# A change to a kernel

A Trainium2 kernel in Tile. Each change is traced through the code before it is run; then its result is given, and at the end why.

## The reference

~~~python
import numpy as np
import jax
import jax.numpy as jnp
def _softmax(x, axis=-1):
    return jax.nn.softmax(x, axis=axis)
def _gelu(x):
    return jax.nn.gelu(x, approximate=True)
def _silu(x):
    return jax.nn.silu(x)
def _sigmoid(x):
    return jax.nn.sigmoid(x)
def _layernorm(x, axis=-1, eps=1e-05):
    m = jnp.mean(x, axis=axis, keepdims=True)
    v = jnp.var(x, axis=axis, keepdims=True)
    return (x - m) / jnp.sqrt(v + eps)
def _scatter_add(tgt, idx, src, axis=0):
    return tgt.at[idx].add(src)
def _segment_sum(src, seg, n):
    return jax.ops.segment_sum(src, seg, n)
kernel_name = 'mk_cond_resid_d2_seqx_r4_6ac99e'
def setup_inputs(seed: int=0):
    np.random.seed(seed)
    _w = jnp.asarray
    def _rec_inputs():
        import jax
        import jax.numpy as jnp
        _rk = jax.random.key(seed)
        x = -0.000125 + 0.9999 * jax.random.normal(jax.random.fold_in(_rk, 1), (16, 256, 256), jnp.float32)
        _lenS = 256 - jax.random.randint(jax.random.fold_in(_rk, 7), (16,), 0, max(1, 256 // 4) + 1, jnp.int32)
        _lenS2 = 256 - jax.random.randint(jax.random.fold_in(_rk, 8), (16,), 0, max(1, 256 // 4) + 1, jnp.int32)
        cond_1024 = jax.random.uniform(jax.random.fold_in(_rk, 11), (16, 256), jnp.float32, 0.0, 0.999927)
        return (x, cond_1024)
    x, cond_1024 = _rec_inputs()
    def _L0_cond_setup():
        import jax, jax.numpy as jnp
        import numpy as np
        DT = 0.001
        key = jax.random.key(seed)
        k1, k2 = jax.random.split(key)
        inputs = jax.random.normal(k1, (16, 512, 256), dtype=jnp.float32)
        initial_state = jax.random.uniform(k2, (16, 256), dtype=jnp.float32)
        return {'inputs': inputs, 'initial_state': initial_state}
    _L0_cond_all = _L0_cond_setup()
    _L0_cond_in = {k: v for k, v in _L0_cond_all.items() if k in ()}
    del _L0_cond_all
    def _L1_cond_setup():
        import jax, jax.numpy as jnp
        import numpy as np
        D, HS, HE, E, K = (256, 512, 256, 8, 2)
        B, T = (4, 256)
        N_SHARED = 1
        key = jax.random.key(seed)
        ks = jax.random.split(key, 9)
        g = lambda k, shape, s: jax.random.normal(k, shape, jnp.float32) * s
        return {'x': g(ks[0], (B, T, D), 1.0), 't_emb': g(ks[1], (B, D), 1.0), 'router_W': g(ks[2], (2 * D, E), 0.01), 'router_bias': jnp.zeros((E,), jnp.float32), 'w1': g(ks[3], (D, HS), 0.02), 'w3': g(ks[4], (D, HS), 0.02), 'w2': g(ks[5], (HS, D), 0.02), 'W1e': g(ks[6], (E, D, HE), 0.02), 'W2e': g(ks[7], (E, HE, D), 0.02)}
    _L1_cond_all = _L1_cond_setup()
    _L1_cond_in = {k: v for k, v in _L1_cond_all.items() if k in ('router_W', 'router_bias', 'w1', 'w3', 'w2', 'W1e', 'W2e')}
    del _L1_cond_all
    return {'x': x, 'cond_1024': cond_1024, 'L1_cond_router_W': _L1_cond_in['router_W'], 'L1_cond_router_bias': _L1_cond_in['router_bias'], 'L1_cond_w1': _L1_cond_in['w1'], 'L1_cond_w3': _L1_cond_in['w3'], 'L1_cond_w2': _L1_cond_in['w2'], 'L1_cond_W1e': _L1_cond_in['W1e'], 'L1_cond_W2e': _L1_cond_in['W2e']}
def reference(x, cond_1024, L1_cond_router_W, L1_cond_router_bias, L1_cond_w1, L1_cond_w3, L1_cond_w2, L1_cond_W1e, L1_cond_W2e):
    import jax
    import jax.numpy as jnp
    def _L0_cond_ref(inputs, initial_state):
        import jax, jax.numpy as jnp
        import numpy as np
        DT = 0.001
        rates = jax.nn.relu(inputs) * DT
        c = initial_state[:, None, :] + jnp.cumsum(rates, axis=1)
        fl = jnp.floor(c)
        prev = jnp.concatenate([jnp.floor(initial_state)[:, None, :], fl[:, :-1, :]], axis=1)
        spikes = fl - prev
        return spikes / DT
    def _L1_cond_ref(x, t_emb, router_W, router_bias, w1, w3, w2, W1e, W2e):
        import jax, jax.numpy as jnp
        import numpy as np
        D, HS, HE, E, K = (256, 512, 256, 8, 2)
        B, T = (4, 256)
        N_SHARED = 1
        Bb, Tt, C = x.shape
        xf = x.reshape(-1, C)
        tf = jnp.broadcast_to(t_emb[:, None, :], (Bb, Tt, C)).reshape(-1, C)
        N = xf.shape[0]
        shared = jax.nn.silu(xf @ w1) * (xf @ w3) @ w2
        s = jax.nn.sigmoid((jnp.concatenate([xf, tf], axis=-1) @ router_W).astype(jnp.float32))
        sel_scores = s + router_bias
        _, topk_idx = jax.lax.top_k(sel_scores, K)
        s_sel = jnp.take_along_axis(s, topk_idx, axis=1)
        denom = s_sel.sum(axis=1, keepdims=True)
        gates = jnp.where(denom > 1e-09, s_sel / (denom + 1e-09), 1.0 / K).astype(x.dtype)
        combine = jnp.zeros((N, E), x.dtype).at[jnp.arange(N)[:, None], topk_idx].add(gates)
        h = jax.nn.gelu(jnp.einsum('nc,ech->enh', xf, W1e), approximate=False)
        y = jnp.einsum('enh,ehc->enc', h, W2e)
        routed = jnp.einsum('ne,enc->nc', combine, y)
        return ((shared + routed) / (N_SHARED + K)).reshape(Bb, Tt, C)
    x = x + _L0_cond_ref(x, cond_1024)
    x = x + _L1_cond_ref(x, cond_1024, L1_cond_router_W, L1_cond_router_bias, L1_cond_w1, L1_cond_w3, L1_cond_w2, L1_cond_W1e, L1_cond_W2e)
    return x
_drawn_inputs = setup_inputs
def setup_inputs(seed=0):
    import zlib
    import numpy as np
    out = dict(_drawn_inputs(seed))
    spreads = {'L1_cond_router_bias': (0.0, 0.646)}
    factors = {'L1_cond_router_W': 5.024, 'L1_cond_W1e': 4.891, 'L1_cond_W2e': 4.037}
    for name, (base, spread) in spreads.items():
        noise = np.random.default_rng([zlib.crc32(name.encode()), seed]).standard_normal(out[name].shape)
        drawn = base * np.exp(spread * noise) if base else spread * noise
        out[name] = jnp.asarray(drawn.astype(out[name].dtype))
    for name, factor in factors.items():
        out[name] = (out[name] * factor).astype(out[name].dtype)
    return out
~~~

## The kernel

This version passes the check below. Parts that the changes do not touch are left out, as marked.

~~~python
import itertools
from contextlib import ExitStack
import numpy as np
import concourse.bass as bass
import concourse.tile as tile
from concourse import mybir
from concourse.ap import dram_disjoint_views
from concourse.bass import ts
from concourse.masks import make_identity
from concourse._compat import with_exitstack
F32 = mybir.dt.float32
BF16 = mybir.dt.bfloat16
# ... lines 13 to 16 left out
PSUM = bass.MemoryType.PSUM
DRAM = bass.MemoryType.DRAM
PE = mybir.EngineType.PE
SP = mybir.EngineType.SP
ACT = mybir.EngineType.Activation
DVE = mybir.EngineType.DVE
POOL = mybir.EngineType.Pool
DT = 0.001
# ... lines 25 to 28 left out
P = 128
N = 512
SEG = 16
TOPK = 2
# ... lines 33 to 46 left out
):
    nc = tc.nc
    B, T, D = x.shape
    HS = w1.shape[1]
    E, _, HE = w1e.shape
    NT = B * T
    KD = D // P
    KH = HE // P
    KS = HS // P
    Q = 32
    NQ = P // Q
    NB = N // T
    J = N // P
    G = KD * NB
    NCHUNK = NT // N
    NTT = NT // P
    NSEG = T // SEG
    NBLK = NT * TOPK // P + E - 1
# ... lines 65 to 69 left out
    AT = 4
    FQ = D // NQ
    ROW = NQ * (FQ + 2)
    const = ctx.enter_context(tc.tile_pool(name="const", bufs=1))
    xin = ctx.enter_context(tc.tile_pool(name="xin", bufs=2))
    prep = ctx.enter_context(tc.tile_pool(name="prep", bufs=2))
    tmp = ctx.enter_context(tc.tile_pool(name="tmp", bufs=1))
    rt = ctx.enter_context(tc.tile_pool(name="rt", bufs=2))
    keepp = ctx.enter_context(tc.tile_pool(name="keepp", bufs=NCHUNK))
    hid = ctx.enter_context(tc.tile_pool(name="hid", bufs=2))
    blk = ctx.enter_context(tc.tile_pool(name="blk", bufs=3))
    dram = ctx.enter_context(tc.tile_pool(name="dram", bufs=1, space=DRAM))
    p_h = ctx.enter_context(tc.tile_pool(name="p_h", bufs=3, space=PSUM))
    p_t = ctx.enter_context(tc.tile_pool(name="p_t", bufs=3, space=PSUM))
    p_acc = ctx.enter_context(tc.tile_pool(name="p_acc", bufs=2, space=PSUM))
# ... lines 85 to 94 left out
    def load_x(i, pieces=(J,)):
# ... lines 96 to 203 left out
    x1s, x1ts = {}, {}
    for i in range(NCHUNK):
        x1ts[i] = keepp.tile([P, J, NQ, FQ + 2], F32, tag="x1t", name=f"x1t_{i}")
# ... lines 207 to 215 left out
    def cond_floor():
        whole = const.tile([P, KD, B], I32, name="whole")
# ... lines 218 to 237 left out
    class Spikes:
        def __init__(self, i):
            def tile(tag, dt=F32, last=T):
                return tmp.tile([P, NB, KD, last], dt, tag=tag, name=f"{tag}_{i}")
# ... lines 242 to 252 left out
        def piece(t, part):
# ... lines 254 to 267 left out
        def rate(self, part, pt):
            b, bb, k, kk = part
            nc.scalar.activation(
# ... lines 271 to 273 left out
                scale=DT,
# ... lines 275 to 304 left out
        def start(self, part):
            b0, bb, k0, kk = part
            for b in range(b0, bb):
                for k in range(k0, kk):
                    at = self.i * NB + b
# ... lines 310 to 315 left out
        def whole(self, part):
# ... lines 317 to 323 left out
        def above(self, part):
            up, ri = self.cut(self.cs, part), self.cut(self.ri, part)
            nc.vector.tensor_tensor(up, ri, up, ALU.is_gt)
        def floor(self, part):
            up, ri = self.cut(self.cs, part), self.cut(self.ri, part)
# ... lines 329 to 348 left out
    class FirstRow:
# ... lines 350 to 401 left out
        def whole(self, j):
# ... lines 403 to 427 left out
        def __init__(self, eng, ns, emit, after=(), rank=0, takes=(), table=None):
# ... lines 429 to 431 left out
    class Ring:
        def __init__(self, bufs):
            self.bufs, self.users = bufs, []
    LAG = {PE: 400, DVE: 220, ACT: 220, POOL: 250, SP: 0, None: 0}
    TABLE = 1300
    def in_order(works, clock, until):
        todo, done, table = list(works), [], [AF.Silu]
        def begin(w):
            t = clock.get(w.eng, 0)
            waits = [d for d in w.after]
            for ring, _ in w.takes:
                if len(ring.users) >= ring.bufs:
                    waits += ring.users[-ring.bufs]
            for d in waits:
                if d.end is None:
                    return None
                t = max(t, d.end + (LAG[w.eng] if d.eng != w.eng else 0))
            return t
        while any(w.end is None for w in until):
            held = any(h.end is not None and s.end is None for h, s in holds)
            ready = [
                (t, w)
                for w in todo
                if not (held and w.table == AF.Silu)
                for t in (begin(w),)
                if t is not None
            ]
            soon, w = min(ready, key=lambda r: r[0])
            _, w = max(
                ((t, v) for t, v in ready if v.eng == w.eng and t <= soon + 60),
                key=lambda r: (r[1].rank, -r[0]),
            )
            t = begin(w)
            if w.table is not None and w.table != table[0]:
                t = max(t, clock[ACT] + TABLE)
            for ring, users in w.takes:
                ring.users.append(users)
            w.at, w.end = t, t + w.ns
            table[0] = w.table or table[0]
            if w.eng is not None:
                clock[w.eng] = w.end
            todo.remove(w)
            done.append(w)
        return sorted(done, key=lambda w: w.at)
    rings = {
# ... lines 477 to 488 left out
    works = []
    def work(eng, ns, emit, after=(), rank=0, table=None, **takes):
        takes = [(rings[r], users) for r, users in takes.items()]
        w = Work(eng, ns, emit, after, rank, takes, table)
        works.append(w)
        return w
    ALL = (0, NB, 0, KD)
    added, ahead = {}, {}
    def elementwise(i, sp=None, loaded=None):
# ... lines 498 to 501 left out
        if sp is None:
# ... lines 503 to 505 left out
            first = work(None, 0, begin, [loaded] if loaded else [], r, xt=xt)
            opened = work(None, 0, on(lambda sp: sp.rate_tile()), [first], r, rates=rates)
            rated = []
            for k in range(KD):
# ... lines 510 to 514 left out
                rated.append(
# ... lines 516 to 523 left out
            if i + 2 < NCHUNK:
# ... lines 525 to 528 left out
                loads[i + 2] = work(SP, 2500, on(load), xn, r)
        else:
            made["sp"] = sp
            rates, xt, rated = [], [], []
            rings["rates"].users.append(rates)
            rings["xt"].users += [[], xt]
        tb, tc_, ta = [], [], []
        scan = work(
            DVE, 2330, on(lambda sp: (sp.scan_tiles(), sp.scan(ALL))), rated, r, tb=tb, tc=tc_
        )
        rates.append(scan)
        above, wholes = [], []
        for b in range(NB):
            row = (b, b + 1, 0, KD)
            total = work(DVE, 850, on(lambda sp, row=row: sp.sums(row)), [scan], r)
            began = []
            for k in range(KD):
                part = (b, b + 1, k, k + 1)
                began.append(work(ACT, 465, on(lambda sp, part=part: sp.start(part)), [total], r))
            whole = work(ACT, 540, on(lambda sp, row=row: sp.whole(row)), began, r)
            wholes.append(whole)
            above.append(work(DVE, 680, on(lambda sp, row=row: sp.above(row)), [whole], r))
        column = work(ACT, 110, on(lambda sp: sp.floor_tiles()), wholes, r, ta=ta)
        floor = work(DVE, 1270, on(lambda sp: sp.floor(ALL)), [*above, column], r)
        tb.append(floor)
        tc_.append(floor)
        spikes = work(DVE, 1260, on(lambda sp: sp.spikes(ALL)), [floor], r)
        ta.append(spikes)
        ahead[i] = floor
        added[i] = work(DVE, 1240, on(lambda sp: sp.add(ALL)), [spikes], r)
        xt.append(added[i])
    loads = {}
    placed = {}
    def route(n):
        group, known, upto = GROUPS[n], hots[n], upto_b[n]
        i0, jj = group[0], J * len(group)
        js = slice(i0 * J, i0 * J + jj)
# ... lines 566 to 568 left out
        def small(tag, shape=(jj, E), dt=F32, bufs=1):
            most = [JJ if d == jj else d for d in shape]
            tile = rt.tile([P, *most], dt, tag=tag, name=f"{tag}_{n}", bufs=bufs)
            return tile[tuple(slice(0, d) for d in (P, *shape))]
        def wide(a):
            return a[:, :, None].to_broadcast([P, jj, E])
        def flat(a):
            return a.rearrange("p j e -> p (j e)")
        def logits(c):
            pl = made["pl", c] = p_t.tile([P, P], F32, tag="pt", name=f"pl_{group[c]}")
            for k in range(KD):
                for j in range(J):
                    nc.tensor.matmul(
                        pl[ts(j, 32), :],
                        lhsT=rw[:, k, :],
                        rhs=x1s[group[c]][:, k, ts(j, P)],
# ... lines 585 to 587 left out
        def shift(c):
            lt = made["lt", c] = rt.tile([P, P], F32, tag="lt", name=f"lt_{group[c]}")
            nc.scalar.activation(
                lt, made.pop(("pl", c)), AF.Identity, bias=rc[:, group[c] : group[c] + 1]
            )
        def turn(c):
            if c == 0:
                made["pn"] = p_t.tile([P, jj, 32], F32, tag="pt", name=f"pn_{n}")
            pn = made["pn"][:, ts(c, J), :]
            nc.tensor.transpose(pn.rearrange("p j e -> p (j e)"), made.pop(("lt", c)), ident)
# ... lines 598 to 601 left out
        def best_places(sc, q):
# ... lines 603 to 605 left out
            nc.vector.tensor_tensor(key, sc, wide(best), ALU.is_equal)
            return key
        first_hot, second_hot = (chosen[:, q, js, :] for q in range(TOPK))
        def first_choice():
# ... lines 610 to 614 left out
            nc.vector.tensor_tensor(key, key, order[:, :jj], ALU.mult)
            key_first = small("first", (jj,), bufs=2)
            nc.vector.tensor_reduce(key_first, key, AX.X, ALU.max)
            for c, i in enumerate(group):
                nc.gpsimd.tensor_copy(
                    x1ts[i][:, :, :, FQ + 1],
                    key_first[:, ts(c, J), None].to_broadcast([P, J, NQ]),
                )
            nc.vector.tensor_tensor(first_hot, key, wide(key_first), ALU.is_equal)
        def second_choice():
            sel2 = small("sel2")
            nc.vector.scalar_tensor_tensor(
                sel2, first_hot, -BIG, made.pop("sel"), ALU.mult, ALU.add
# ... lines 628 to 630 left out
            nc.vector.tensor_tensor_scan(
                flat(run), keep_e[:, : jj * E], flat(key), 0.0, ALU.mult, ALU.add
            )
            nc.vector.scalar_tensor_tensor(second_hot, run, 1.0, key, ALU.is_equal, ALU.mult)
# ... lines 635 to 639 left out
            with nc.allow_low_precision(reason="whole numbers up to 256"):
                nc.vector.tensor_tensor_scan(
                    flat(upto), keep_js[jj], flat(known), 0.0, ALU.mult, ALU.add
# ... lines 643 to 645 left out
        def ranks():
# ... lines 647 to 661 left out
            if final_group:
                counts.append(p_t.tile([P, E], F32, tag="pt", name="pcnt"))
# ... lines 664 to 666 left out
        def rows(i, h):
            px = made[i, h] = p_t.tile([P, 2, D], F32, tag="pt", name=f"px_{i}_{h}")
            for q in range(2):
                for k in range(KD):
                    nc.tensor.transpose(
                        px[:, q, ts(k, P)], x1s[i][:, k, ts(2 * h + q, P)], ident
                    )
        def keep_rows(i, h):
            nc.scalar.copy(
                x1ts[i][:, ts(h, 2), :, :FQ],
                made.pop((i, h)).rearrange("p q (g f) -> p q g f", f=FQ),
            )
        def place():
            mine = small("mine", (TOPK, jj, E))
            nc.vector.scalar_tensor_tensor(
                mine.rearrange("p q j e -> p q (j e)"),
                flat(made.pop("pr"))[:, None].to_broadcast([P, TOPK, jj * E]),
# ... lines 684 to 686 left out
                ALU.mult,
            )
            at_i = made["at"] = small("at_i", (TOPK, jj), I32, 2)
            with nc.allow_low_precision(reason="one whole number and zeros are added"):
                nc.vector.tensor_reduce(at_i, mine, AX.X, ALU.add)
        def scatter(i, j):
            c = (i - i0) * J + j
            for q in range(TOPK):
                nc.gpsimd.indirect_dma_start(
                    out=xs_w[(i * J + j) * TOPK + q][:, :],
                    out_offset=bass.IndirectOffsetOnAxis(ap=made["at"][:, q, c : c + 1], axis=0),
                    in_=x1ts[i][:, j].rearrange("p g f -> p (g f)"),
# ... lines 699 to 701 left out
        for c, i in enumerate(group):
            pl = []
            read[i] = [work(PE, 850, lambda c=c: logits(c), [added[i]], r, pt=pl)]
            pl.append(work(ACT, 280, lambda c=c: shift(c), read[i], r))
# ... lines 706 to 709 left out
        after = [work(PE, 150 + 110 * len(group), turns, shifted, r, pt=held)]
        if final_group:
            warmed = work(ACT, 120, warm_up, [ahead[group[-1]]], r, AF.Sigmoid)
            after.append(warmed)
        score = work(ACT, 230, scores, after, r, AF.Sigmoid)
        if final_group:
            holds.append((warmed, score))
        held.append(score)
        wide_ns = 255 if jj > J else 220
        first = work(DVE, 6 * wide_ns + 70, first_choice, [score], r)
        second = work(DVE, 7 * wide_ns + 100, second_choice, [first], r)
        if not final_group:
            carried = work(ACT, 110, carry, [second], r - 5)
        if n > 0:
            second.after.append(chains[n - 1])
# ... lines 725 to 727 left out
        rank = work(PE, 250, ranks, [second], r, pt=held)
        if final_group:
            rank.takes.append((rings["pt"], []))
        placing = work(DVE, 650 if jj == J else 780, place, [rank], r)
        held.append(placing)
        done = placing
        for i in group:
            for h in range(J // 2):
                px = []
                w = work(PE, 520, lambda i=i, h=h: rows(i, h), [added[i]], r - 500, pt=px)
                kept[i, h] = work(ACT, 490, lambda i=i, h=h: keep_rows(i, h), [w], 0)
                px.append(kept[i, h])
                read[i].append(w)
# ... lines 741 to 749 left out
    thirds = []
    def wide(i):
        return 1 if i == NCHUNK - 1 else 2
    class Piece:
        work = None
        def __init__(self, chunk, kind, amount, emit, ring, **kw):
            self.chunk, self.kind, self.amount = chunk, kind, amount
            self.emit, self.ring, self.then = emit, ring, []
            self.__dict__.update(kw)
    class Then:
        work = None
        def __init__(self, eng, ns, emit):
            self.eng, self.ns, self.emit = eng, ns, emit
    def tokens_of(i, j, n):
        return final.get((i, j), x1ts[i][:, j : j + n, :, :FQ])
    def shared_hidden(i, slices):
        made = {}
        def up(u, cols, m):
            if (u, cols.start, m) == (0, 0, 0):
                hts[i] = hid.tile([P, KS, N], F32, tag="ht", name=f"hs_{i}")
            n = cols.stop - cols.start
            ph = p_h.tile([P, n], F32, tag="ph", name=f"ph_{i}_{u}_{cols.start}_{m}")
            for k in range(KD):
                nc.tensor.matmul(
                    ph,
                    lhsT=(w1_sb, w3_sb)[m][:, k, ts(u, P)],
                    rhs=x1s[i][:, k, cols],
                    start=(k == 0),
                    stop=(k == KD - 1),
                )
            made[u, cols.start, m] = ph
        def silu(u, cols):
            n = cols.stop - cols.start
            act = made[u, cols.start] = hid.tile([P, n], F32, tag="act", name=f"as_{i}_{u}_{cols.start}")
            nc.scalar.activation(act, made.pop((u, cols.start, 0)), AF.Silu)
        def gate(u, cols):
            nc.vector.tensor_tensor(
                hts[i][:, u, cols],
                made.pop((u, cols.start)),
                made.pop((u, cols.start, 1)),
                ALU.mult,
            )
        for cols in slices:
            n = (cols.stop - cols.start) / N
            for u in range(KS):
                first, second = (
                    Piece(
                        i,
                        "up",
                        n / 2,
                        lambda u=u, cols=cols, m=m: up(u, cols, m),
                        "ph",
                        opens=(u, cols.start, m) == (0, 0, 0),
                    )
                    for m in range(2)
                )
                second.then = [
                    Then(ACT, 60 + n * 440, lambda u=u, cols=cols: silu(u, cols)),
                    Then(DVE, 110 + n * 550, lambda u=u, cols=cols: gate(u, cols)),
                ]
                second.pair = first
                yield first
                yield second
    def shared_out(i):
        n = wide(i)
        pas = {}
        def part(h, q, c=None):
            if c is not None:
                pas[h] = p_acc.tile([P, D // 2], F32, tag="acc", name=f"pa_{i}_{h}_{c}")
                to, cols = pas[h], ts(c, D // 2)
            else:
                if q == 0:
                    pas[h] = p_acc.tile([P, n, D], F32, tag="acc", name=f"pa_{i}_{h}")
                to, cols = pas[h][:, q, :], slice(0, D)
            for s in range(KS):
                nc.tensor.matmul(
                    to,
                    lhsT=hts[i][:, s, ts(n * h + q, P)],
                    rhs=w2_sb[:, s, cols],
                    start=(s == 0),
# ... lines 830 to 836 stand in the diff
                THIRD,
                to,
                ALU.mult,
                ALU.add,
            )
            if c == 1:
                part_done(i, h, 1)
        def put(h):
            third = x1s[i][:, :, ts(h, n * P)]
            nc.scalar.activation(
                third, pas[h].rearrange("p q (k t) -> p (q k) t", t=n * P), AF.Copy, scale=THIRD
            )
            thirds.append((i, h * n, third))
        for h in range(J // n):
            if (i, h) == (NCHUNK - 1, J - 1):
                for c in range(2):
                    piece = Piece(
                        i, "out", 0.25, lambda h=h, c=c: part(h, 0, c), "acc", half=h // 2
                    )
                    piece.then = [Then(DVE, 330, lambda h=h, c=c: add_half(h, c))]
                    yield piece
                continue
            for q in range(n):
                piece = Piece(
                    i,
                    "out",
                    0.5,
                    lambda h=h, q=q: part(h, q),
                    "acc" if q == 0 else None,
                    half=h * n // 2,
                )
                if q == n - 1:
                    piece.then = [Then(ACT, 500, lambda h=h: put(h))]
# ... lines 870 to 875 stand in the diff
        third = third.rearrange("p q (g f) -> p q g f", f=FQ)
        nc.vector.tensor_tensor(bs, bs, third, ALU.add)
        part_done(i, j, wide(i))
    done = {t: 0 for t in range(NTT)}
    final = {}
    def part_done(i, j, n):
        for t in range(i * J + j, i * J + j + n):
            done[t] += 1
        if all(done[t] == 2 for t in range(i * J + j, i * J + j + n)):
            eng = nc.sync if i == NCHUNK - 1 else nc.gpsimd
            eng.dma_start(
                out=of[ts(i, N), :].rearrange("(j p) d -> p j d", p=P)[:, j : j + n],
                in_=final[i, j].rearrange("p j g f -> p j (g f)"),
            )
    def all_shared():
        for i in range(NCHUNK):
            if i == 0:
                out, upto = shared_out(0), T // P
                yield from shared_hidden(0, [slice(0, P), slice(P, T)])
                yield from itertools.islice(out, upto)
                yield from shared_hidden(0, [slice(T, N)])
                yield from out
                continue
            yield from shared_hidden(i, [slice(0, N)])
            if i > 1:
                yield from shared_out(i - 1)
        yield from shared_out(NCHUNK - 1)
    shared = list(all_shared())
    owed = []
    def unit(n=1, whole=True):
        while n > 0:
            while owed:
                owed.pop(0).emit()
            if not shared:
                raise StopIteration
            piece = shared.pop(0)
            piece.emit()
            owed.extend(piece.then)
            n -= piece.amount
        while whole and owed:
            owed.pop(0).emit()
    idle = p_acc.tile([P, N], F32, tag="acc", name="idle")
    def keep_busy(n):
        for _ in range(n):
            nc.tensor.matmul(idle, lhsT=busy[:, :P], rhs=busy, start=True, stop=True)
    with tc.manual_schedule(engines={PE, ACT, DVE}):
        sp = Spikes(0)
        sp.rate_tile()
        one = FirstRow(sp)
        row = (1, 2, 0, KD)
        keep_busy(4)
        pts = [one.turn(0)]
        turn_cond()
        cond_floor()
        pts.append(one.turn(1))
        keep_busy(3)
        one.rate(0, pts[0])
        one.keep_x(0, pts[0])
        one.rate(1, pts[1])
        sp.scan_tiles()
        sp.floor_tiles(copy=nc.gpsimd.tensor_copy)
        one.scan(0)
        one.sums(0)
        one.whole(0)
        one.keep_x(1, pts[1])
# ... lines 941 to 950 left out
        unit(0.25)
        one.whole(1)
        sp.scan((1, 2, 0, 1))
        one.compare(1)
        unit(0.25)
        sp.keep_x(row, pt)
        one.floor(1)
        unit(0.25)
        one.spikes(1)
        unit(0.25)
        one.add(1)
        sp.scan((1, 2, 1, 2))
        unit(0.25, whole=False)
        sp.sums(row)
        unit(0.25, whole=False)
        sp.start(row)
        unit(0.25, whole=False)
        sp.whole(row)
# ... lines 969 to 976 left out
        unit(0.25, whole=False)
# ... lines 978 to 983 left out
        unit(0.5)
    with tc.issue_after(floored[0].ins):
        nc.gpsimd.dma_start(out=xs_w[NPAIR + E][E * REGION :, :], in_=zero)
        for i in range(NCHUNK):
            nc.gpsimd.tensor_copy(
                x1ts[i][:, :, :, FQ], twice_i[:, ts(i, J)][:, :, None].to_broadcast([P, J, NQ])
# ... lines 990 to 992 left out
        for name, pair, single in (
            ("single", 0, 1),
            ("pair", 1, 0),
# ... lines 996 to 999 left out
        ):
# ... lines 1001 to 1005 left out
            nc.gpsimd.affine_select(
# ... lines 1007 to 1009 left out
                fill=float(pair),
# ... lines 1011 to 1020 left out
    def plan():
        loads[2], loads[3] = (work(None, ns, lambda: None) for ns in (0, 4000))
        added[0] = work(None, 0, lambda: None)
        n, placing = 0, []
        for i in range(1, NCHUNK + 1):
            if i < NCHUNK:
                elementwise(i, *((sp1,) if i == 1 else (None, loads[i])))
            if GROUPS[n][-1] == i - 1:
                placing.append(route(n))
                n += 1
        behind, hold, gates, users, acc = [], {0: []}, {}, {}, []
        rings["ht"].users += [[], hold[0]]
        rings["acc"].users.append(acc)
        for piece in shared:
            takes, after = {}, list(behind)
            i = piece.chunk
            if piece.ring is not None:
                takes[piece.ring] = users[piece] = []
            if piece.kind == "up":
                after.append(added[i])
                if piece.opens:
                    takes["ht"] = hold[i] = []
            else:
                after += gates.get(i, [])
            w = piece.work = work(PE, piece.amount * 3440, piece.emit, after, -1, **takes)
            behind = [w]
            if piece.kind == "up" and piece.then:
                pair, act = piece.pair, []
                if pair not in users:
                    users[pair] = []
                    rings["ph"].users.append(users[pair])
                (a, d) = piece.then
                silu = a.work = work(
                    a.eng, a.ns, a.emit, [pair.work] if pair.work else [], 2000, AF.Silu, act=act
                )
                gate = d.work = work(d.eng, d.ns, d.emit, [silu, w], 2000)
                act.append(gate)
                users[pair].append(silu)
                users[piece].append(gate)
                gates.setdefault(i, []).append(gate)
            elif piece.kind == "out":
                hold[i].append(w)
                if piece.ring is not None:
                    acc = users[piece]
                for t in piece.then:
                    first = [scattered[i, piece.half]] if t.eng == DVE else read[i]
                    t.work = work(t.eng, t.ns, t.emit, [w, *first], 2000)
                    acc.append(t.work)
        return [*placing, *kept.values()]
    last = ctx.enter_context(ExitStack())
    last.enter_context(tc.manual_schedule(engines={PE, DVE, ACT}))
    load_experts(0)
    until = plan()
    planned = in_order(works, {PE: 1500, DVE: 0, ACT: 0, POOL: 0, SP: 0}, until)
    for w in planned:
        w.emit()
    for w in works:
        if w.eng == POOL and w.end is None:
            w.emit()
    while shared[0].work.end is not None:
        owed += [t for t in shared.pop(0).then if t.work.end is None]
    for piece in shared:
        piece.then = [t for t in piece.then if t.work.end is None]
# ... lines 1084 to 1086 left out
    FITS = "made on the chip from counts that add up to the number of rows"
    for e in range(E):
        end = nc.values_load(
            ends_i[0:1, e : e + 1],
            engines=[SP],
# ... lines 1092 to 1103 left out
    nc.vector.tensor_tensor_scan(
# ... lines 1105 to 1108 left out
        ALU.mult,
        ALU.add,
    )
    single, pair, twice, slope, by_rows = (
        by_slot[name][:, 0:1] for name in ("single", "pair", "twice", "slope", "rows")
# ... lines 1114 to 1116 left out
    nc.vector.tensor_scalar(to_slot, ends[:, 0], float(PAIRS), single, ALU.add, ALU.mult)
    nc.vector.scalar_tensor_tensor(to_slot, cpx[:, 1:], slope, to_slot, ALU.mult, ALU.add)
# ... lines 1119 to 1121 left out
    nc.vector.scalar_tensor_tensor(
        parts[:, :E], mine, twice, by_slot["from"], ALU.mult, ALU.add
# ... lines 1124 to 1126 left out
    nc.vector.scalar_tensor_tensor(parts[:, 1:], mine, pair, parts[:, 1:], ALU.mult, ALU.add)
    table_f = const.tile([P, 2], F32)
    nc.vector.tensor_scalar(table_f[:, 1:2], which, float(E - 1), float(EW), ALU.min, ALU.mult)
    nc.vector.scalar_tensor_tensor(
        parts[:, 1:], nblk[:, 0], single, parts[:, 1:], ALU.mult, ALU.add
    )
    nc.vector.tensor_tensor(parts, parts, past, ALU.mult)
    first = const.tile([P, 1], F32)
    nc.vector.tensor_reduce(first, parts, AX.X, ALU.add)
    nc.vector.tensor_scalar(first, first, bidx, by_rows, ALU.subtract, ALU.mult)
    nc.vector.scalar_tensor_tensor(
        table_f[:, 0:1], which, float(REGION), first, ALU.mult, ALU.add
# ... lines 1139 to 1145 left out
    nc.vector.tensor_scalar(which, which, -1.0, float(E), ALU.mult, ALU.add)
    nc.vector.tensor_scalar(diag, ident, which, None, ALU.mult)
    rows_f = rt.tile([P, NSLOT], F32, tag="lt", name="rows_f")
    nc.vector.tensor_scalar(rows_f, ident[:, :NSLOT], table_f[:, 0:1], None, ALU.mult)
    unit(2.5)
# ... lines 1151 to 1158 left out
    for _ in range(3):
        unit(1)
        add_third()
        add_third()
# ... lines 1163 to 1165 left out
    to = const.tile([P, NBLK], I32)
    LOADED = 8
    def load_rows(n, begin, end):
        slot, b, nb = jobs[n]
        engines = [SP] if nb > 1 and slot else [SP, ACT]
# ... lines 1171 to 1175 left out
        if slot < LOADED:
            first_rows[slot] = nc.values_load(
                table[slot : slot + 1, 0:1], engines=engines, **known
            )
        elif slot not in first_rows:
            last = min(slot + 4, jobs[end - 1][0] + 1, PAIRS if nb > 1 else NSLOT)
            _, rows = nc.values_load_multi_w_load_instructions(
                rows_i[0:1, slot:last], engines=engines, **known
            )
            first_rows.update(zip(range(slot, last), rows))
        row = first_rows.pop(slot)
        at = (b - jobs[begin][1]) % AT
        if at == 0:
            groups[b] = blk.tile([P, AT, NQ, FQ + 2], F32, tag="xb", name=f"xb_{b}")
        xb = groups[b - at][:, at : at + nb].rearrange("p n g f -> p (n g) f")
        rows = xs[bass.ds(row, nb * P), :].rearrange("(g r) f -> r g f", r=Q)
        for q in range(NQ):
            on_act = q >= 2 if slot == 0 else nb == 1 and q == NQ - 1
            (nc.scalar if on_act else nc.sync).dma_start(
                out=xb[ts(q, Q)], in_=rows[:, :, ts(q, FQ + 2)]
            )
        job[n] = {"xb": xb}
    def load_w(n):
        slot = jobs[n][0]
        off = nc.values_load(
            table[slot : slot + 1, 1:2],
            engines=[DVE],
# ... lines 1203 to 1209 left out
    def turn_x(n):
        slot, _, nb = jobs[n]
        xt = blk.tile([P, 2 * NQ, KD, Q], F32, tag="xbt", bufs=2, name=f"xbt_{slot}")[:, : nb * NQ]
        nc.vector.transpose(
            xt.rearrange("p g k r -> p g (k r)"), job[n].pop("xb")[:, :, :FQ]
        )
        job[n]["xt"] = xt
    def places(n, n_end):
# ... lines 1218 to 1221 left out
        xb = groups.pop(b)[:, :blocks]
        at = blk.tile([P, AT, NQ], F32, tag="at", name=f"at_{b}", bufs=2)
        at = at[:, :blocks]
        shape = [P, n_end - n, nb * NQ]
        nc.vector.tensor_tensor(
            at.rearrange("p (s n) g -> p s (n g)", n=nb),
            xb[:, :, :, FQ + 1].rearrange("p (s n) g -> p s (n g)", n=nb),
# ... lines 1229 to 1231 left out
        nc.vector.tensor_tensor(at, at, xb[:, :, :, FQ], ALU.add)
        nc.vector.tensor_tensor(
            at, at, quad[:, None, :].to_broadcast([P, blocks, NQ]), ALU.mult
        )
        with nc.allow_low_precision(reason="one whole number and zeros are added"):
            nc.vector.tensor_reduce(to[:, bs], at, AX.X, ALU.add)
    def up_block(n):
        slot, _, nb = jobs[n]
        w, xt = job[n].pop("w"), job[n].pop("xt")
        ph = p_h.tile([P, KH, 2 * P], F32, tag="ph", name=f"phe_{slot}")[:, :, : nb * P]
        for m in range(KH):
            for k in range(KD):
                nc.tensor.matmul(
                    ph[:, m, :].rearrange("p (g r) -> p g r", r=Q),
                    lhsT=w[:, k, ts(m, P)],
# ... lines 1247 to 1251 left out
        nc.scalar.activation(ht, ph, AF.Gelu)
        job[n]["ht"] = ht
    def down_block(n):
        slot, b, nb = jobs[n]
        ht = job[n].pop("ht")
        off = nc.values_load(
            table[slot : slot + 1, 1:2],
            engines=[PE],
# ... lines 1260 to 1263 left out
        py = p_acc.tile([P, 2, D], F32, tag="acc", name=f"py_{slot}")[:, :nb]
        for j in range(nb):
            for k in range(KH):
                nc.tensor.matmul(
                    py[:, j],
                    lhsT=ht[:, k, ts(j, P)],
                    rhs=we[:, bass.ds(off + KD * HE + k * D, D)],
# ... lines 1271 to 1273 left out
        for j in range(nb):
            yb = blk.tile([P, D], F32, tag="yb", bufs=4, name=f"yb_{b + j}")
            nc.scalar.copy(yb, py[:, j])
            nc.gpsimd.indirect_dma_start(
                out=ys_w[b + j][:, :],
                out_offset=bass.IndirectOffsetOnAxis(ap=to[:, b + j : b + j + 1], axis=0),
                in_=yb,
                in_offset=None,
                bounds_check=NT * TOPK - 1,
# ... lines 1283 to 1285 left out
    gates = const.tile([P, TOPK, NTT], F32)
    def make_gates():
        for q in range(TOPK):
            nc.vector.tensor_tensor(chosen[:, q], sig, chosen[:, q], ALU.mult)
            nc.vector.tensor_reduce(gates[:, q, :], chosen[:, q], AX.X, ALU.add)
            yield
        den = const.tile([P, NTT], F32, name="den")
        nc.vector.tensor_tensor(den, gates[:, 0, :], gates[:, 1, :], ALU.add)
# ... lines 1294 to 1297 left out
        nc.vector.tensor_tensor(den, den, ok, ALU.mult)
        nc.vector.tensor_scalar(ok, ok, -0.5, 0.5, ALU.mult, ALU.add)
        yield
        for q in range(TOPK):
            nc.vector.tensor_tensor(gates[:, q, :], gates[:, q, :], den, ALU.mult)
            nc.vector.tensor_tensor(gates[:, q, :], gates[:, q, :], ok, ALU.add)
        nc.vector.tensor_scalar(gates, gates, THIRD, None, ALU.mult)
        yield
    gating = make_gates()
    needed = []
    def run_blocks(begin, end):
        coming = list(range(begin, end))
        def load_to(b):
            while coming and jobs[coming[0]][1] <= b:
                load_rows(coming.pop(0), begin, end)
        load_to(jobs[begin][1] + 2 * AT)
        load_w(begin)
        for n in range(begin, end + 2):
            slot, b, nb = jobs[n] if n < end else (None, None, None)
            if n < end and n != 1:
                turn_x(n)
            if n == 0:
                load_w(1)
                turn_x(1)
                unit(1)
            if n < end:
                at = (b - jobs[begin][1]) % AT
                if nb > 1 and at == AT - nb:
                    places(n - 1, n + 1)
                elif nb == 1 and at == 2:
                    places(n - 2, min(n + 2, end))
            if begin <= n - 1 < end:
                up_block(n - 1)
            if n > 0 and n + 1 < end:
                load_w(n + 1)
            if begin <= n - 2:
                down_block(n - 2)
            if n < end:
                load_to(b + 2 * AT + (nb if nb > 1 else 0))
                if b >= 8:
                    next(gating, None)
                if b >= 16 and b % AT == 0 and thirds:
                    add_third()
                if b == MOST - 3:
                    needed.append(
                        nc.values_load(
                            total_i[0:1, :],
                            min_val=0,
                            max_val=NBLK,
                            skip_runtime_bounds_check_because=FITS,
                        )
                    )
    run_blocks(0, MOST - PAIRS)
    with tc.If(needed[0] > MOST):
        run_blocks(MOST - PAIRS, NSLOT)
    last.close()
    ycs = {}
    BACK = ("rates", "ta", "tb", "tc")
    places_w = we.rearrange("p (n j q g f) -> p n j q g f", j=2, q=TOPK, g=NQ, f=FQ)
    SLOTS = len(BACK) + places_w.shape[1]
    LAST = NCHUNK - 1
    pairs = [
        (i, h) for i in [*range(LAST - 2), LAST, LAST - 2, LAST - 1] for h in range(J // 2)
    ]
    def fetch(n):
        if n < len(pairs):
            i, h = pairs[n]
            slot = n % SLOTS
            if slot < len(BACK):
                yc = tmp.tile([P, 2, TOPK, NQ, FQ], F32, tag=BACK[slot], name=f"yc_{i}_{h}")
            else:
                yc = places_w[:, slot - len(BACK)]
            rows = ys[ts(i * (J // 2) + h, 2 * P * TOPK), :]
            nc.sync.dma_start(
                out=yc.rearrange("p j q g f -> p j q (g f)"),
# ... lines 1373 to 1429 stand in the diff
    "L1_cond_router_W",
    "L1_cond_router_bias",
    "L1_cond_w1",
    "L1_cond_w3",
    "L1_cond_w2",
    "L1_cond_W1e",
    "L1_cond_W2e",
]
def kernel(**inputs):
    import concourse.bacc as _bacc
    import concourse.tile as _tile
    from concourse.bass_utils import run_bass_kernel_spmd as _run
    nc = _bacc.Bacc("TRN2", target_bir_lowering=False, num_devices=1)
    arrays, args = {}, []
    for name in _INS:
        a = np.ascontiguousarray(inputs[name])
        arrays[f"in_{name}_dram"] = a
        args.append(
            nc.dram_tensor(
                f"in_{name}_dram", a.shape, mybir.dt.from_np(a.dtype), kind="ExternalInput"
            ).ap()
        )
    args.append(
        nc.dram_tensor("out_0_dram", inputs["x"].shape, F32, kind="ExternalOutput").ap()
    )
    with _tile.TileContext(nc) as tc:
        kernel_body(tc, *args)
    r = _run(nc, [arrays], core_ids=[0])
    return r.results[0]["out_0_dram"]
~~~

## The check

Each version is built for the chip and then run in the instruction-level simulator with its race detector on. The run must end, and the outputs must be finite and agree with the reference within bounds. A version can fail by a data race, a semaphore race, a deadlock, NaN or inf, wrong values, a read of memory that it has not written, or a refusal by the build. The simulator fills memory that was never written with NaN and refuses most reads of bytes that still belong to an earlier tile. Tile gives a tile its slot at its first write; tiles of one tag take their slots in the order in which the code first writes them, while other ready work may be reordered; a deadlock over slots is found when the kernel is built.

## Change 1, to the kernel above

~~~diff
--- before.py
+++ after.py
@@ -830,7 +830,7 @@
                     stop=(s == KS - 1),
                 )
         def add_half(h, c):
-            to = final[i, h][:, :, ts(c, NQ // 2)]
+            to = tokens_of(i, h, 1)[:, :, ts(c, NQ // 2)]
             nc.vector.scalar_tensor_tensor(
                 to,
                 pas[h].rearrange("p (q g f) -> p q g f", q=1, f=FQ),
@@ -870,6 +870,8 @@
                 yield piece
     def add_third():
         i, j, third = thirds.pop(0)
+        add_to_tokens(i, j, third)
+    def add_to_tokens(i, j, third):
         bs = tokens_of(i, j, wide(i))
         if wide(i) == 1:
             bs = bs[:, 0].rearrange("p (k g) f -> p k g f", k=KD)
@@ -1373,57 +1375,91 @@
                 in_=rows.rearrange("(j p q) d -> p j q d", p=P, q=TOPK),
             )
             ycs[n] = yc
-    def scale(n):
-        if n % 2 and n < len(pairs):
-            i, h = pairs[n]
+    def scale(n, q):
+        i, h = pairs[n]
+        for j in range(2):
+            t = i * J + 2 * h + j
+            y = ycs[n][:, j, TOPK - 1 - q]
+            nc.scalar.activation(y, y, AF.Copy, scale=gates[:, q, t : t + 1])
+    SCALED = range(3, len(pairs), 2)
+    def add_back(n, q):
+        i, h = pairs[n]
+        yc, w = ycs[n], wide(i)
+        y = yc[:, :, TOPK - 1 - q]
+        x = yc[:, :, TOPK - q] if q else x1ts[i][:, ts(h, 2), :, :FQ]
+        if n in SCALED:
+            nc.vector.tensor_tensor(y, y, x, ALU.add)
+        else:
             for j in range(2):
                 t = i * J + 2 * h + j
-                for q in range(TOPK):
-                    y = ycs[n][:, j, TOPK - 1 - q]
-                    nc.scalar.activation(y, y, AF.Copy, scale=gates[:, q, t : t + 1])
-    def combine():
+                nc.vector.scalar_tensor_tensor(
+                    y[:, j], y[:, j], gates[:, q, t : t + 1], x[:, j], ALU.mult, ALU.add
+                )
+        for j in range(0, 2, w):
+            final[i, 2 * h + j] = y[:, j : j + w]
+            if q == TOPK - 1:
+                part_done(i, 2 * h + j, w)
+    def last_plan():
+        first = len(works)
+        rings.update(ph=Ring(3), act=Ring(2), acc=Ring(2))
+        land = work(None, 5750, lambda: None)
+        back = {}
+        for n, (i, h) in enumerate(pairs):
+            after = [land]
+            emit = lambda: None
+            if n >= SLOTS:
+                after += back[n - SLOTS]
+                emit = lambda n=n: fetch(n)
+            land = work(SP, 1950, emit, after)
+            y, r = [land], 1000 - 10 * n
+            for q in range(TOPK):
+                ns = 810
+                if n in SCALED:
+                    y = [*y, work(ACT, 850, lambda n=n, q=q: scale(n, q), [land], r)]
+                    ns = 690
+                y = [work(DVE, ns, lambda n=n, q=q: add_back(n, q), y, r)]
+            back[n] = y
+        for i, j, third in thirds:
+            work(DVE, 640, lambda a=(i, j, third): add_to_tokens(*a))
+        thirds.clear()
+        behind, tw, users, gates_of, acc = [], {}, {}, {}, []
+        for piece in shared:
+            takes, after = {}, list(behind)
+            if piece.ring is not None:
+                takes[piece.ring] = users[piece] = []
+            if piece.kind == "out":
+                after += gates_of.get(piece.chunk, [])
+            w = tw[piece] = work(PE, piece.amount * 3440, piece.emit, after, 0, **takes)
+            behind = [w]
+            if piece.kind == "up" and piece.then:
+                a, d = piece.then
+                pair, act = piece.pair, []
+                if pair not in users:
+                    users[pair] = []
+                    rings["ph"].users.append(users[pair])
+                silu = work(a.eng, a.ns, a.emit, [tw[pair]] if pair in tw else [], 3000, act=act)
+                gate = work(d.eng, d.ns, d.emit, [silu, w], 3000)
+                act.append(gate)
+                users[pair].append(silu)
+                users[piece].append(gate)
+                gates_of.setdefault(piece.chunk, []).append(gate)
+            elif piece.kind == "out":
+                if piece.ring is not None:
+                    acc = users[piece]
+                for t in piece.then:
+                    put = work(t.eng, t.ns, t.emit, [w], 2000)
+                    acc.append(put)
+                    if t.eng == ACT:
+                        ns = 340 if wide(piece.chunk) == 1 else 640
+                        work(DVE, ns, add_third, [put], 500)
+        return in_order(works[first:], {PE: 600, ACT: 1500, DVE: 0, SP: 0}, works[first:])
+    with tc.manual_schedule(engines={DVE, ACT, PE}):
         for n in range(SLOTS):
             fetch(n)
-        scale(1)
-        for n, (i, h) in enumerate(pairs):
-            yc = ycs.pop(n)
-            for q in range(TOPK):
-                y = yc[:, :, TOPK - 1 - q]
-                x = yc[:, :, TOPK - q] if q else x1ts[i][:, ts(h, 2), :, :FQ]
-                if n % 2:
-                    nc.vector.tensor_tensor(y, y, x, ALU.add)
-                else:
-                    for j in range(2):
-                        t = i * J + 2 * h + j
-                        nc.vector.scalar_tensor_tensor(
-                            y[:, j], y[:, j], gates[:, q, t : t + 1], x[:, j], ALU.mult, ALU.add
-                        )
-                if not q:
-                    scale(n + 3)
-                    yield
-            for j in range(0, 2, wide(i)):
-                final[i, 2 * h + j] = yc[:, j : j + wide(i), 0]
-                part_done(i, 2 * h + j, wide(i))
-            fetch(n + SLOTS)
-            yield
-    comb = combine()
-    with tc.manual_schedule(engines={DVE, ACT}):
-        unit(2)
-        steps = 2 * len(pairs)
-        pieces = len(shared)
-        for n in range(pieces):
-            unit(shared[0].amount, whole=False)
-            share = [min(steps, steps * m // (pieces - 3)) for m in (n, n + 1)]
-            for _ in range(share[1] - share[0]):
-                next(comb, None)
-                while thirds and thirds[0][:2] in final:
-                    add_third()
-        for _ in comb:
-            pass
-        while thirds:
-            add_third()
-        while owed:
-            owed.pop(0).emit()
+        _lp = last_plan()
+        for w in _lp:
+            print("EM", w.eng, round(w.at), w.emit.__code__.co_firstlineno, w.emit.__defaults__)
+            w.emit()
 _INS = [
     "x",
     "cond_1024",
~~~

### Trace

1. The diff, hunk by hunk.
 - `add_half` takes `tokens_of(i, h, 1)` in place of `final[i, h]`; it touches x1ts or a yc buffer.
 - `add_third` is split, and `add_to_tokens(i, j, third)` holds the body.
 - `scale(n, q)` and `add_back(n, q)` replace `combine`. They touch yc (tags rates, ta, tb, tc, and `we`), x1ts, `gates`, `final` and `done`.
 - `last_plan` builds works for SP, ACT, DVE and PE with fresh rings ph 3, act 2, acc 2, and sorts them by modelled start. It replaces the `unit` loop and the final `owed` drain.
 - The block adds PE to the manually ordered engines, prints each work and emits it.

2. Sizes. NT = 4096, NCHUNK = 8, J = 4, KD = 2, NQ = 4, FQ = 64. `pairs` has 16 entries in chunk order 0,1,2,3,4,7,5,6. A yc holds 2*2*4*64 = 1024 fp32. With `we` holding 8 experts of 1024 columns (inferred, as its allocation is left out), SLOTS = 4 + 8 = 12.

3. Does `tokens_of` give `add_half` a legal shape? Before combining it is `x1ts[7][:, 3:4, :, :64]`, that is [128,1,4,64]; `ts(c, 2)` leaves [128,1,2,64]. `pas[h].rearrange("p (q g f) ...", q=1)` on 128 columns is [128,1,2,64]. After combining, `y[:, j : j + 1]` has the same form. One PSUM input on VectorE is allowed. The shapes agree.

4. Can a third be lost when `final` moves? Before q=0 it goes into x1ts, which q=0 adds as `x`. Between the two it goes to `yc[:, :, 1]`, which q=1 adds as `yc[:, :, TOPK - q]`. After q=1 it goes to `yc[:, :, 0]`. `part_done` runs once from q=1 and once from the third, so the store is emitted at `done == 2` from the current `final`. Nothing is lost.

5. Scaling. SCALED is 3,5,...,15. Pair 1 now takes the `scalar_tensor_tensor` path, so it is scaled once. For n=3, q=0, add_back follows [land, scale]; q=1 follows [q0 work, scale]. Every gate is applied exactly once.

6. Refetch. Trips 12 to 15 reuse slots 0 to 3, which belong to pairs 0 to 3 (chunks 0 and 1). `after += back[n - SLOTS]` puts the fetch after the q=1 add. Could a later third still touch the old tile? Pending thirds have no predecessor and DVE's clock starts at 0, while the first land ends at 5750. They are queued oldest first, so chunks 0 and 1 come early. Outs of those chunks should have left `shared` far before. No slot cycle appears.

7. Is anything in `owed` dropped? The last printed `unit` before the tail is `unit(1)` at n == 0 with `whole=True`, which drains it. `run_blocks` is printed in full and calls no other. Closed by `while whole and owed`.

8. Rings. An `up` pair split at the boundary is covered by `if pair not in users`. ph, act and acc bounds match the pools' 3, 2 and 2. For ht, PE order places out(i-2) before hidden(i), so a two-slot pool suffices.

9. Names resolved at emission: `pas` is a dictionary keyed by h alone. For ordinary halves each h is opened once, and `put(h)` reads its own. For (7,3) there are two pieces, c=0 and c=1, and each runs `pas[h] = p_acc.tile([P, D // 2], ...)`. `add_half(h, c)` reads `pas[h]`. The removed loop called `unit(..., whole=False)`, whose first act is to emit `owed`, so add_half(3,0) always came before part(3,0,1). Which line now keeps that order? `put = work(t.eng, t.ns, t.emit, [w], 2000)` ties add_half(0) to c=0 only, and c=1 follows only `behind`, the gates of its chunk and the acc ring.

10. Modelled times, with t the end of the h=2 piece of chunk 7 and the engines otherwise free.
 - c=0 takes 0.25*3440 = 860: t to t+860. Its ring wait is put(1), t-1000+400, already past.
 - put(2) on ACT starts at t+220 and ends at t+720.
 - c=1 waits for ring users[-2], which is put(2): t+720+400 = t+1120, later than t+860.
 - The third of h=2 on DVE is ready at t+720+220 = t+940 and costs 340, so DVE is held to t+1280.
 - add_half(0) is ready at t+860+220 = t+1080. At the pick for t+940 the window is t+1000, so rank 2000 does not help; it starts at t+1280.
 `sorted(done, key=lambda w: w.at)` then emits part(3,0,1) at t+1120 before add_half(3,0) at t+1280.

11. Consequence. When add_half(3,0) is emitted, `pas[3]` is pa_7_3_1. It adds the shared output's columns 128–255 into columns 0–127; add_half(3,1) reads the same tile for columns 128–255. The c=0 tile is never read. Tile's dependencies follow the emitted order, so there is no race, no unwritten read and no cycle: two readers of a written bank simply get the wrong operand.

12. Could other load reverse the order? If put(2) slips by about 80 ns or more on a busy ACT, the third is ready at t+1020 or later, add_half falls inside the 60 ns window and may go first at t+1080. Loads end near 5750 + 16*1950 = 36950. Shared work is PE bound before the tail (6*3440 = 20640 per chunk against about 12200 on DVE), so a dozen or more units, over 40 µs, probably remain. That makes the ending free of scale and add_back work, as step 10 assumes. The exact number is not derivable from the printed lines.

13. Size of the error. Chunk 7's last 128 tokens get a wrong half of `shared / 3`. Spikes of 1/DT = 1000 enter some tokens, so their shared terms are large, and a swapped half should exceed a tolerance. The print lines alter no data; lambdas and `add_third` have `__code__`.

14. Weighing. Token movement, rings, refetch and owed work close. The open place is the shared key `pas[3]`: the planned order most likely emits the second half's matmul before the first half's add. Finite wrong values are forecast, with the remaining doubt in the modelled timing of step 12.

Verdict before the run: it gives wrong values (chance of passing: 20 in 100).

### Result

The version gave wrong values.

~~~text
output 0 (16, 256, 256): relative error 8.150e-02 (under 2e-2 is asked for); farthest at (15, 199, 119): 170.3922119140625 for -62.23189926147461
~~~

## Trying a fix

Step 9 found this fault. Row (15, 199) is token 4039, that is chunk 7, j = 3, and column 119 lies in the first half, `c == 0`, where `add_half(3, 0)` read `pas[3]` holding `pa_7_3_1`. The repair gives each half its own key in `pas`.

~~~diff
--- before.py
+++ after.py
@@ -816,6 +816,6 @@
         def part(h, q, c=None):
             if c is not None:
-                pas[h] = p_acc.tile([P, D // 2], F32, tag="acc", name=f"pa_{i}_{h}_{c}")
-                to, cols = pas[h], ts(c, D // 2)
+                pas[h, c] = p_acc.tile([P, D // 2], F32, tag="acc", name=f"pa_{i}_{h}_{c}")
+                to, cols = pas[h, c], ts(c, D // 2)
             else:
                 if q == 0:
@@ -834,5 +834,5 @@
             nc.vector.scalar_tensor_tensor(
                 to,
-                pas[h].rearrange("p (q g f) -> p q g f", q=1, f=FQ),
+                pas[h, c].rearrange("p (q g f) -> p q g f", q=1, f=FQ),
                 THIRD,
                 to,
~~~

Each `add_half` now reads the tile its own `part` wrote, whichever is emitted first. `put` keeps its key h. No work, order or tile size changes. Both halves may be live together, which fits the 2 buffers of `p_acc`, since the acc ring places c=1 after put(2). The remaining risk is a second value fault hidden under the 8.150e-02, in the moves of `final` or in the refetches. The row and column of the farthest element speak against it. Chance of passing: 93 in 100.

The patched version passed the check.

The pass confirms the key as the fault: the patch changes neither works nor their order. It cures the fault and takes back nothing of the change. It was not run on a chip. Both edits bear on the same lookup, and neither was tested alone. The forecast's "The row and column of the farthest element speak against it" claimed too much, as one element says nothing of the others; the pass does.

## Why change 1 failed

The rule comes from the code: a lookup made when a closure is emitted binds to the latest entry, so where two works share a key and a reader needs the first one's entry, that reader must be emitted before the next writer. `last_plan` has no such edge from add_half(3, 0) to the c = 1 piece. In the passing kernel, `unit` gave it by emptying `owed` before the next piece. A chip would compute the same wrong sums, since the instructions themselves name the wrong tile; not run.

The trace in hindsight. Step 9 decided it, with step 10's times; the recount agrees: 860, t+1120, t+940, t+1080, t+1280. The patched version differs from the failing one in the key alone, so its pass bears out the emitted order.

Step 12 is false in "about 12200 on DVE", which fits neither plan. In `plan`, before the tail, `elementwise` takes 2*690 + 2330 + 2*850 + 2*680 + 1270 + 1260 + 1240 = 10540 per chunk from chunk 2 on and the gates 4*660 = 2640, so 13180, and the printed DVE works of `route` add 3680 for a group of one chunk or about 2130 per chunk for a group of two: about 15300 to 16900. In `last_plan` a chunk has gates 2640, thirds 2*640 = 1280 and add_back usually 2*810 + 2*690 = 3000, together 6920. Both are below the 20640 on PE, so its comparison holds. Step 11 is false in "two readers of a written bank simply get the wrong operand": only add_half(3, 0) gets a wrong operand, since pa_7_3_1 is the right tile for add_half(3, 1).

The result settles step 13's doubt about size. Step 2's 12 slots rest on the left-out allocation of `we`, and step 6's "should have left `shared` far before" is a guess; the patched version keeps both lines, so the check found no fault there.

To carry over. When emission moves from a fixed loop to a sorted plan, check every dictionary that closures read at emission: where a later writer reuses a key and the reader needs the earlier entry, the reader must be emitted before it, by a dependency (direct or through other works) or by some other fixed order; otherwise each needs its own key or its own reference to the tile.
